# A change to a kernel

A Trainium2 kernel in raw Bass. Each change is traced through the code before it is run; then its result is given, and at the end why.

## The inputs

The reference program's inputs, by name, type and shape:

~~~text
x: float32 [3125, 128]
src: int32 [100000]
dst: int32 [100000]
L0_gnn_kernel: float32 [128, 128]
L0_gnn_kernel_attention: float32 [256, 1]
L1_gnn_Wm1: float32 [256, 256]
L1_gnn_bm1: float32 [256]
L1_gnn_Wm2: float32 [256, 256]
L1_gnn_bm2: float32 [256]
L1_gnn_Wm3: float32 [256, 128]
L1_gnn_bm3: float32 [128]
L1_gnn_Wn1: float32 [256, 256]
L1_gnn_bn1: float32 [256]
L1_gnn_Wn2: float32 [256, 128]
L1_gnn_bn2: float32 [128]
~~~

## The kernel

This version passes the check below. Parts that the changes do not touch are left out, as marked.

~~~python
import concourse.bass as bass
from concourse import mybir
from contextlib import ExitStack
P = 128
N = 3125
D = 128
H = 256
E = 100000
NBLK, BLK = 25, 125
TILES = 784
QROWS, QTILES = 112, 7
REAL_ROWS = E // (QTILES * P)
REST = E - REAL_ROWS * QTILES * P
PAD_DST = N
WIN = 25
SBLK, SW = 5, 625
WM = WIN * SBLK
NWIN = N // WIN
# ... lines 19 to 25 left out
PR = 4
BPT = 4
TURNS_A = (NBLK - 1) // BPT
BANK_BLKS = 3
CH = -(-NBLK // BANK_BLKS)
# ... lines 31 to 41 left out
GROUPS = TILES // GT
GW = 42
# ... lines 44 to 46 left out
NPAD = N + 1 + GW
STEPS = (N + GW) // GW + 1
EPS_ALPHA = 1e-07
EPS_LN = 1e-05
# ... lines 51 to 62 left out
class Counted:
    def __init__(self, ctx, nc, name):
        self.sem = ctx.enter_context(nc.semaphore(name))
        self.n = 0
    def inc(self, instruction, by=1):
# ... lines 68 to 74 stand in the diff
        EL = QTILES * P
        e_src = sb("e_src", [QROWS, EL], i32)
# ... lines 77 to 98 left out
        w_sb = sb("w_sb", [D, D], fp32)
        wT = sb("wT", [D, D], fp32)
        att_sb = sb("att_sb", [D, 2], fp32)
        wk = sb("wk", [D, D + 2], fp32)
        a1b = sb("a1b", [D, P], fp32)
# ... lines 104 to 109 stand in the diff
        keys_read = ctx.enter_context(nc.semaphore("keys_read"))
        loaded = ctx.enter_context(nc.semaphore("loaded"))
        k_turned = ctx.enter_context(nc.semaphore("k_turned"))
        k_copied = ctx.enter_context(nc.semaphore("k_copied"))
        ka_done = ctx.enter_context(nc.semaphore("ka_done"))
        wk_ready = ctx.enter_context(nc.semaphore("wk_ready"))
        x_turned = ctx.enter_context(nc.semaphore("x_turned"))
        x_copied = ctx.enter_context(nc.semaphore("x_copied"))
        h_done = ctx.enter_context(nc.semaphore("h_done"))
# ... lines 119 to 121 left out
        iota_done = ctx.enter_context(nc.semaphore("iota_done"))
# ... lines 123 to 128 left out
        range_back = ctx.enter_context(nc.semaphore("range_back"))
        dst16_ready = ctx.enter_context(nc.semaphore("dst16_ready"))
        dst16_out = ctx.enter_context(nc.semaphore("dst16_out"))
        windows_ready = ctx.enter_context(nc.semaphore("windows_ready"))
        groups_ready = ctx.enter_context(nc.semaphore("groups_ready"))
        tables_out = ctx.enter_context(nc.semaphore("tables_out"))
        tables_back = ctx.enter_context(nc.semaphore("tables_back"))
        passes_done = ctx.enter_context(nc.semaphore("passes_done"))
# ... lines 137 to 142 stand in the diff
            pool.memset(e_src[:, :], 0).then_inc(padded, 1)
            pool.memset(e_dst[:, :], PAD_DST).then_inc(padded, 1)
            pool.memset(onesf[:, :], 1.0).then_inc(iota_done, 1)
            pool.wait_ge(iota_done, 1)
            pool.affine_select(out=T.ident[:, :], in_=onesf[:, :], compare_op=ALU.is_equal, fill=0.0, base=0,
                               pattern=[[-1, P]], channel_multiplier=1).then_inc(iota_done, 1)
            for out, pattern, base, mult in ((up1[:, :], [[1, TILES]], 1, 0), (down[:, :], [[-1, TILES]], TILES, 0),
                                             (edge[:, :], [[WIN, 2]], 0, WIN),
                                             (steps[:, :], [[GW, STEPS]], 0, 0),
                                             (T.iota_n[:, :], [[1, SW + 1]], 0, 0),
                                             (T.iota_m[:, :, :, :], [[WM, WPB], [1, WM + 1], [0, TPT]], 0, 0),
                                             (T.iota_h[:, :, :, :], [[WM, WPB], [1, WM + 1], [0, HEAD]], 0, 0)):
                pool.iota(out, pattern, base=base, channel_multiplier=mult,
                          allow_small_or_imprecise_dtypes=True).then_inc(iota_done, 1)
            pool.memset(ones_n[:, :], 1.0).then_inc(eye_ready, 1)
            pool.wait_ge(eye_ready, 1)
# ... lines 159 to 164 stand in the diff
            for tile, lst in ((e_src, src), (e_dst, dst)):
                sp.dma_start(tile[0:REAL_ROWS, :], lst[0:REAL_ROWS * EL].rearrange("(q n) -> q n", n=EL)).then_inc(edges_in, 16)
                sp.dma_start(tile[REAL_ROWS:REAL_ROWS + 1, 0:REST], lst[REAL_ROWS * EL:E].rearrange("(q n) -> q n", q=1)).then_inc(edges_in, 16)
            sp.dma_start(w_sb[:, :], w0).then_inc(loaded, 16)
            sp.dma_start(att_sb[:, :], att.rearrange("(c f) o -> f (c o)", c=2), allow_slow_non_contiguous=True).then_inc(loaded, 16)
            sp.dma_start(T.x1[:, :, :], x.rearrange("(b n) f -> n b f", b=NBLK)).then_inc(loaded, 16)
# ... lines 171 to 180 left out
            with nc.allow_non_contiguous_dma(reason="a few hundred words"):
                sp.dma_start(scr_win.rearrange("(q c) -> q c", c=1), wtabi[0:NWIN, :], allow_slow_non_contiguous=True).then_inc(tables_out, 16)
            sp.wait_ge(groups_ready, 1)
            sp.dma_start(scr_pass[0, :].rearrange("(q r) -> q r", r=2), gpass[:, :]).then_inc(tables_out, 16)
            sp.dma_start(scr_pass[1, :].rearrange("(q r) -> q r", r=2), gbt[:, 0, :]).then_inc(tables_out, 16)
            sp.wait_ge(tables_out, 48)
            sp.dma_start(T.win_tab[0:1, 0:NWIN], scr_win.rearrange("(o n) -> o n", o=1)).then_inc(tables_back, 16)
            sp.dma_start(prow[0:1, :], scr_pass[0:1, :]).then_inc(tables_back, 16)
            sp.dma_start(T.base_row[0:1, :], scr_pass[1:2, :]).then_inc(tables_back, 16)
# ... lines 190 to 197 stand in the diff
                dve.wait_ge(step_done.sem, step_done.inc(ins))
            dve.wait_ge(edges_in, 64)
            dve.tensor_copy(keys[:, 3, :], e_dst[:, :]).then_inc(keys_ready, 1)
            step(dve.tensor_copy(keys[:, 2, :], e_src[:, :]))
            step(dve.tensor_scalar(e_blk[:, :], keys[:, 2, :], 1678.0, None, ALU.mult))
            step(dve.tensor_single_scalar(e_blk[:, :], e_blk[:, :], 20, ALU.logical_shift_right))
            step(dve.tensor_copy(blkf[:, :], e_blk[:, :]))
            dve.scalar_tensor_tensor(keys[:, 1, :], blkf[:, :], -float(SW), keys[:, 2, :], ALU.mult, ALU.add).then_inc(keys_ready, 1)
# ... lines 206 to 260 left out
        def _(pe):
# ... lines 262 to 291 left out
        def _(act):
            for b in range(NBLK):
                act.wait_ge(x_turned, b + 1)
                act.activation(xT[:, b * BLK:(b + 1) * BLK], psT[1 + b % 3][:, 0:BLK], ACT.Copy).then_inc(x_copied, 1)
            for b in range(NBLK):
                act.wait_ge(h_done, b + 1)
                act.activation(T.hx[:, b + 1, :], psT[b % 4][0:BLK, 0:D + 2], ACT.Copy).then_inc(h_copied, 1)
            for c in range(7):
                n0, n1 = c * 512, min(N, (c + 1) * 512)
                act.wait_ge(s1_done, c + 1)
                act.activation(T.s1r[:, n0:n1], psT[c % 4][:, 0:n1 - n0], ACT.Copy).then_inc(s1_copied, 1)
# ... lines 303 to 321 stand in the diff
        def sem(name):
            return ctx.enter_context(nc.semaphore(name))
        W2 = D + 1
        SWE, WME = SW + 1, WM + 1
        HALF = SWE // 2
        xn = T.x1
        hx, s1r = T.hx, T.s1r
        cnt = sb("cnt", [P, 2, N], fp32)
        pr = sb("pr", [BLK, PR, N], fp32)
# ... lines 331 to 337 left out
        row_at = sb("row_at", [P, 2, GATHERED], i32)
        caps = sb("caps", [BLK, 2], fp32)
# ... lines 340 to 345 stand in the diff
        head_free = sem("head_free")
        row_ready = sem("row_ready")
        apart_ready = sem("apart_ready")
        third_ready = sem("third_ready")
        gathered = [[sem(f"row_in{i}_{k}") for k in range(GATHERED)] for i in range(2)]
# ... lines 351 to 354 left out
        bank_read = sem("bank_read")
# ... lines 356 to 360 left out
        leaky_ready = sem("leaky_ready")
        exp_ready = sem("exp_ready")
# ... lines 363 to 375 stand in the diff
            return range(start, start + BANKS_AT[in_pair]) if v >= 0 else ()
        def blocks(eng, body):
            body(0, -1)
            with eng.Fori(0, TURNS_A, 1) as t:
                t = bounded(t, 0, TURNS_A - 1)
# ... lines 381 to 414 left out
        def _(sp):
            for s in range(2):
                sp.sem_inc(stage_out[s], 16)
            def body(t, v):
                for u in range(WPB):
                    w = (v + 1) * WPB + u
                    if u == 0:
                        sp.wait_ge(prob_ready, (t * BPT + v + 2) * 2)
                        sp.sem_inc(sp_order, 1)
                    sp.wait_ge(bank_read, t * (BPT * WPB) + w + 3)
# ... lines 425 to 435 stand in the diff
            def body(t, v):
                load(t, v, 0, WPB)
                for u in range(WPB):
                    w = (v + 1) * WPB + u
                    first, _ = tiles(u)
                    pool.wait_ge(head_free, t * (BPT * WPB) + w + 1)
                    pool.tensor_copy(row_at[:, w % 2, :], T.n_idx[:, bass.ds(first, GATHERED)]).then_inc(row_ready, 1)
                    pool.wait_ge(row_ready, t * (BPT * WPB) + w + 1)
                    pool.sem_inc(pool_order, 1)
                    for s in range(GATHERED):
# ... lines 446 to 451 stand in the diff
            pe.sem_inc(window_summed, 2)
            pe.sem_inc(ring_free, RING)
            pe.sem_inc(chunk_done, CH)
            def sum_chunk(t, v, c):
                n = (v // 2) * CH + c
                if c in (0, CUT_CH):
                    pe.wait_ge(prob_ready, (t * BPT + 2 * (v // 2)) * 2 + (5 if c == 0 else 6))
                pe.wait_ge(chunk_added, t * (2 * CH) + n + 1)
                first = (v // 2) * 2
                for a, b in enumerate(chunk(c)):
                    for k in range(2):
                        last = pe.matmul(psO[n % 2][0:BLK, a * W2:(a + 1) * W2], pr[:, (first + k) % PR, b * BLK:(b + 1) * BLK],
                                         hx[:, bass.ds(t * BPT + first + k, 1), 0:W2].rearrange("p o w -> p (o w)"), start=(k == 0), stop=(k == 1))
                last.then_inc(chunk_done, 1)
# ... lines 466 to 478 left out
            def tile(n, now, slot, t, v, u):
                bank = psC[((v + 1) * WPB + u) % 2]
                for s in range(TPT):
                    pe.wait_ge(ring_ready[s], now)
                    for k in range(2):
                        last = pe.matmul(bank[0:WME, k, 0:HALF], ring_m[:, bass.ds(slot, 1), :, s].rearrange("p o m -> p (o m)"),
                                         ring_n[:, bass.ds(slot, 1), s, k * HALF:(k + 1) * HALF].rearrange("p o n -> p (o n)"),
                                         start=False, stop=True, skip_group_check=True)
                last.then_inc(ring_free, 1)
            def after(t, v, u):
                w = (v + 1) * WPB + u
                pe.wait_ge(third_ready, t * (BPT * WPB) + w + 2)
                for k in range(2):
                    last = pe.matmul(psC[w % 2][0:WME, k, 0:HALF], head_m[:, w % 2, :, GATHERED], head_n[:, w % 2, GATHERED, k * HALF:(k + 1) * HALF],
# ... lines 493 to 500 stand in the diff
            regs = [act.alloc_register(f"act_win{i}") for i in range(WPB)]
            def apart_of(u, made):
                third = act.snap(act.snap(regs[u % WPB], min_val=0, max_val=PACK * TILES) >> 10, min_val=0, max_val=TILES - 1) + GATHERED
                act.wait_ge(third_ready, made + 1)
                act.activation(apart[:, :], T.iota_n[:, :], ACT.Square, bias=T.edge_keys[:, 1, bass.ds(third, 1)], scale=-1.0).then_inc(apart_ready, 1)
            def third_hot(w, made):
                act.wait_ge(apart_ready, made + 1)
                act.activation(head_n[:, w % 2, GATHERED, :], apart[:, :], ACT.Relu, bias=1.0, scale=-1.0).then_inc(third_ready, 1)
# ... lines 509 to 512 left out
            def body(t, v):
# ... lines 514 to 523 left out
                for u in range(WPB):
# ... lines 525 to 528 left out
                    act.activation(stage[0:WME, w % 2, :].rearrange("p (k n) -> p k n", k=2), psC[w % 2][0:WME, :, 0:HALF], ACT.Copy,
                                   accum_out=T.edges_of[0:WME, bass.ds(t * (BPT * WPB) + w, 1)]).then_inc(bank_read, 1)
                    third_hot(w + 1, made + u)
                    if u == CAP_AT:
                        act.wait_ge(leaky_ready, (t * BPT + v + 2) * 2)
                        act.activation(slot, slot, ACT.Relu, bias=caps[:, 0:1], scale=-1.0).then_inc(capped_ready, 1)
                    if u == EXP_AT:
# ... lines 536 to 543 stand in the diff
                dve.wait_ge(chain.sem, chain.inc(ins))
            dve.memset(caps[:, 0:1], 2.0 * CLIP).then_inc(caps_ready, 1)
            dve.memset(caps[:, 1:2], CLIP).then_inc(caps_ready, 1)
            dve.sem_inc(chunk_added, 2)
            dve.tensor_copy(block_keys[:, 0, :], T.row_keys[:, :, :].rearrange("p c n -> p (c n)")).then_inc(keys_shifted, 1)
            def add_chunk(t, v, c):
                n = (v // 2) * CH + c
                blks = chunk(c)
# ... lines 552 to 587 left out
            def after(t, v, u):
# ... lines 589 to 592 left out
                if u == SHIFT_AT:
                    shift_keys(v)
# ... lines 595 to 603 stand in the diff
                den = T.den[:, blks[0]:blks[-1] + 1]
                step(dve.tensor_scalar(den, acc[:, blks[0]:blks[-1] + 1, D], EPS_ALPHA, None, ALU.add))
                step(dve.reciprocal(den, den))
                for b in blks:
                    last = dve.scalar_tensor_tensor(xn[:, b, :], acc[:, b, 0:D], T.den[:, b:b + 1], xn[:, b, :], ALU.mult, ALU.add)
                step(last)
# ... lines 610 to 777 stand in the diff
        def sb(name, shape, dt):
            return ctx.enter_context(nc.sbuf_tensor(name, shape, dt))
        def sem(name):
            return ctx.enter_context(nc.semaphore(name))
        self.T, self.out = T, out
        self.cuts = [(a * BLK, min(NBLK, a + self.CB) * BLK) for a in range(0, NBLK, self.CB)]
# ... lines 784 to 799 left out
        self.var_ready = sem("var_ready")
        self.std_ready = sem("std_ready")
        self.rows_ready = sem("rows_ready")
        self.out_done = sem("out_done")
        self.chain = Counted(ctx, nc, "chain_u")
    def sync(self, sp):
        T = self.T
        rows = self.out.rearrange("(b n) f -> n b f", b=NBLK)
# ... lines 808 to 811 left out
    def tensor(self, pe):
        T, cuts, psM, psU, psV, msg, u1 = self.T, self.cuts, self.psM, self.psU, self.psV, self.msg, self.u1
# ... lines 814 to 842 left out
    def scalar(self, act):
        T, cuts = self.T, self.cuts
# ... lines 845 to 858 left out
    def vector(self, dve):
        T, cuts, psM, psV = self.T, self.cuts, self.psM, self.psV
        CUTS = len(cuts)
        def step(ins):
            dve.wait_ge(self.chain.sem, self.chain.inc(ins))
        for c in range(CUTS + 4):
            if c < CUTS:
# ... lines 866 to 872 left out
                bs = slice(a // BLK, z // BLK)
# ... lines 874 to 884 left out
            if c >= 4:
                a, z = cuts[c - 4]
                bs = slice(a // BLK, z // BLK)
# ... lines 888 to 892 left out
            if 3 <= c <= CUTS + 2:
                a, z = cuts[c - 3]
                bs = slice(a // BLK, z // BLK)
# ... lines 896 to 907 left out
def messages(nc, T, wm2, bm2, table_a, table_b, scr_dst, bm3, wm3, bn1, wn1, wn2, bn2, out):
    with ExitStack() as ctx:
        def sb(name, shape, dt):
            return ctx.enter_context(nc.sbuf_tensor(name, shape, dt))
        def sem(name):
            return ctx.enter_context(nc.semaphore(name))
# ... lines 914 to 937 left out
        loaded = sem("loaded_m")
# ... lines 939 to 953 left out
        rest_ready = sem("rest_ready_m")
        part2_ready = sem("part2_ready")
        part3_ready = sem("part3_ready")
        bias_ready = sem("bias_ready")
# ... lines 958 to 963 stand in the diff
        block = ctx.enter_context(nc.Block())
# ... lines 965 to 978 left out
        def _(sp):
# ... lines 980 to 990 left out
            def body(n, i, first, last):
                sp.reg_load(regs, T.base_i[0:1, bass.ds(i, GUN)])
                for u in range(GUN):
                    base = sp.snap(regs[u], min_val=0, max_val=N + 1)
# ... lines 995 to 1004 left out
        def _(pool):
            pool.iota(third_i[:, :], [[0, 1]], base=0, channel_multiplier=1).then_inc(setup_done, 1)
            def body(n, i, first, last):
                for u in range(GUN):
                    for k in range(GT):
                        if k % FETCH == 0:
                            pool.wait_ge(idx_ready, (n + u) * (GT // FETCH) + k // FETCH + 1)
                            pool.sem_inc(pool_order, 1)
                        pool.indirect_dma_start(ga[:, u, k, :], None, table_a,
                                                bass.IndirectOffsetOnAxis(ap=idx[:, u, k:k + 1], axis=0)).then_inc(gathered[u][k], 16)
            def end(p):
                pool.wait_ge(tables_next, p + 1)
                pool.sem_inc(pool_order, 1)
            sweeps(pool, None, body, end)
        @block.tensor
        def _(pe):
# ... lines 1021 to 1083 left out
        def _(act):
# ... lines 1085 to 1096 left out
            def part2(n, u, q):
                act.wait_ge(rest_ready, (n + u) * 2 + q + 3)
                act.activation(h2[1][:, u % 2, 2 * q:2 * q + 2, :], rest1[:, u % 2, 2 * q:2 * q + 2, :], ACT.Copy).then_inc(part2_ready, 1)
            def start(n):
                for u in range(GUN):
# ... lines 1102 to 1107 stand in the diff
                    part1(n, u, 0)
                    if not last:
# ... lines 1110 to 1122 left out
        def _(dve):
            def step(ins):
                dve.wait_ge(chain.sem, chain.inc(ins))
# ... lines 1126 to 1164 left out
            def rest(n, u, q):
# ... lines 1166 to 1203 left out
            def end(p):
                dve.wait_ge(agg_added, (p + 1) * GROUPS + 2)
                dve.tensor_scalar(T.edge_keys[:, 3, 0:TILES], T.edge_keys[:, 3, 0:TILES], -float(GW), None, ALU.add).then_inc(sweep_done, 1)
                dve.tensor_scalar(T.neg_base[:, :], T.neg_base[:, :], -float(GW), None, ALU.add).then_inc(sweep_done, 1)
                dve.tensor_scalar(T.base_row[:, :], T.base_row[:, :], float(GW), float(N + 1), ALU.add, ALU.min).then_inc(sweep_done, 1)
                dve.wait_ge(sweep_done, p * 4 + 3)
# ... lines 1210 to 1215 stand in the diff
class Tables:
    pass
def gnn_kernel(nc, x, src, dst, w0, att, wm1, bm1, wm2, bm2, wm3, bm3, wn1, bn1, wn2, bn2, out):
    def dram(name, shape, dt):
        return nc.dram_tensor(name, shape, dt, kind="Internal").ap()
    scr_tile = dram("scr_tile", (2, TILES), fp32)
    scr_dst = dram("scr_dst", (TILES * P,), i16)
    scr_win = dram("scr_win", (NWIN,), i32)
    scr_pass = dram("scr_pass", (2, GROUPS), fp32)
    scr_eye = dram("scr_eye", (SW, SW + 1), bf16)
    table_a = dram("table_a", (N, H), fp32)
    table_b = dram("table_b", (NPAD, 3 * H), bf16)
    with ExitStack() as ctx:
        def sb(name, shape, dt):
            return ctx.enter_context(nc.sbuf_tensor(name, shape, dt))
        T = Tables()
        T.edge_keys = sb("edge_keys", [P, 4, KEYS], fp32)
        T.src_idx = sb("src_idx", [P, TILES], i32)
        T.iota_n = sb("iota_n", [P, SW + 1], i16)
        T.win_tab = sb("win_tab", [1, NWIN + WPB], i32)
        T.base_row = sb("base_row", [1, GROUPS], fp32)
        T.base_i = sb("base_i", [1, GROUPS], i32)
        T.base_all = sb("base_all", [P, GROUPS], fp32)
        T.neg_base = sb("neg_base", [P, GROUPS], fp32)
        T.passes_f = sb("passes_f", [1, 1], fp32)
        T.passes_i = sb("passes_i", [1, 1], i32)
        T.edges_of = sb("edges_of", [P, NWIN], fp32)
        T.ident = sb("ident", [P, P], fp32)
        T.x1 = sb("x1", [BLK, NBLK, D], fp32)
        T.den = sb("den", [BLK, NBLK], fp32)
# ... lines 1246 to 1251 stand in the diff
            T.iota_m = sb_early("iota_m", [P, WPB, WM + 1, TPT], i16)
# ... lines 1253 to 1265 stand in the diff
        T.wa = sb("wa_u", [P, 2, H], fp32)
# ... lines 1267 to 1274 stand in the diff
def kernel(**inputs):
    import numpy as np
# ... lines 1277 to 1288 left out
~~~

## The check

Each version is built for the chip and then run in the instruction-level simulator with its race detector on. The run must end, and the outputs must be finite and agree with the reference within bounds. A version can fail by a data race, a semaphore race, a deadlock, NaN or inf, wrong values, a read of memory that it has not written, or a refusal by the build. The simulator fills memory that was never written with NaN and refuses most reads of bytes that still belong to an earlier tile. The race detector takes semaphore waits and drains, with what follows from them, as order. Queue order serves between TensorE's matmuls and transposes, except in the row-tile case below; on another engine it does not order a compute instruction's write after an earlier compute instruction's read, whatever the distance. It also counts as data races, when nothing orders them, two engines on one PSUM bank and 32-partition quadrant, reads included; two matmuls from different row tiles of one tiling mode into one bank and quadrant; and two Pool instructions in which different Q7 cores both read or both write the same 16 partitions, the cores being counted from each operand's start partition. A wait on an engine's compute instruction covers its earlier compute instructions. Most reads of SBUF or PSUM bytes last written under another tensor's name are refused, padding included.

## Change 1, to the kernel above

~~~diff
--- before.py
+++ after.py
@@ -68,7 +68,7 @@
         instruction.then_inc(self.sem, by)
         self.n += by
         return self.n
-def index_tables(nc, src, dst, x, w0, att, T, scr_tile, scr_dst, scr_win, scr_pass, scr_eye):
+def index_tables(nc, src, dst, x, w0, att, T, scr_tile, scr_dst, scr_win, scr_pass, scr_eye, table_b):
     with ExitStack() as ctx:
         def sb(name, shape, dt):
             return ctx.enter_context(nc.sbuf_tensor(name, shape, dt))
@@ -104,6 +104,7 @@
         xT = sb("xT", [D, N], fp32)
         ones_n = sb("ones_n", [BLK, SW + 1], bf16)
         eye = sb("eye", [BLK, SBLK, SW + 1], bf16)
+        zpad = sb("zpad", [NPAD - N, 3 * H], bf16)
         KB = 3
         psK = [ctx.enter_context(nc.psum_tensor(f"psK{i}", [P, 512], fp32)) for i in range(KB)]
         psT = [ctx.enter_context(nc.psum_tensor(f"psT{i}", [P, 512], fp32)) for i in range(4)]
@@ -137,6 +138,8 @@
         step_done = Counted(ctx, nc, "step_done")
         eye_ready = ctx.enter_context(nc.semaphore("eye_ready"))
         eye_out = ctx.enter_context(nc.semaphore("eye_out"))
+        zpad_ready = ctx.enter_context(nc.semaphore("zpad_ready"))
+        zpad_out = ctx.enter_context(nc.semaphore("zpad_out"))
         block = ctx.enter_context(nc.Block())
         @block.gpsimd
         def _(pool):
@@ -159,6 +162,7 @@
             for k in range(SBLK):
                 pool.affine_select(out=eye[:, k, :], in_=ones_n[:, :], compare_op=ALU.is_equal, fill=0.0, base=k * BLK,
                                    pattern=[[-1, SW + 1]], channel_multiplier=1).then_inc(eye_ready, 1)
+            pool.memset(zpad[:, :], 0.0).then_inc(zpad_ready, 1)
         @block.sync
         def _(sp):
             sp.wait_ge(padded, 2)
@@ -190,8 +194,11 @@
             sp.dma_start(T.base_all[:, :], scr_pass[1:2, :].broadcast_to([P, GROUPS])).then_inc(tables_back, 16)
             sp.wait_ge(eye_ready, 1 + SBLK)
             sp.dma_start(scr_eye.rearrange("(k p) n -> p k n", p=BLK), eye[:, :, :]).then_inc(eye_out, 16)
+            sp.wait_ge(zpad_ready, 1)
+            sp.dma_start(table_b[N:NPAD, :], zpad[:, :]).then_inc(zpad_out, 16)
             sp.wait_ge(eye_out, 16)
             sp.wait_ge(dst16_out, 16)
+            sp.wait_ge(zpad_out, 16)
         @block.vector
         def _(dve):
             def step(ins):
@@ -303,19 +310,7 @@
             act.activation(T.s2_low[:, :], T.hx[:, 1:NBLK + 1, D + 1], ACT.Copy, bias=CLIP, scale=SLOPE)
             act.activation(T.s2_up[:, :], T.hx[:, 1:NBLK + 1, D + 1], ACT.Copy, bias=CLIP)
             act.activation(T.hx[:, :, D:D + 1], onesf[0:BLK, 0:NBLK + 1].rearrange("p (b o) -> p b o", o=1), ACT.Copy)
-def layernorm(dve, step, T, rows, moments_ready, std_ready, cuts, cut_ready):
-    for b in range(NBLK):
-        last = dve.bn_aggr(T.mv[:, b, :], T.stats[:, b, :])
-    step(last)
-    step(dve.tensor_scalar(T.den[:, :], T.mv[:, :, 1], EPS_LN, None, ALU.add))
-    dve.sem_inc(moments_ready, 1)
-    dve.wait_ge(std_ready, 1)
-    step(dve.reciprocal(T.den[:, :], T.std[:, :]))
-    for a, z in cuts:
-        for b in range(a // BLK, z // BLK):
-            last = dve.tensor_scalar(rows[:, b, :], rows[:, b, :], T.mv[:, b, 0:1], T.den[:, b:b + 1], ALU.subtract, ALU.mult)
-        last.then_inc(cut_ready, 1)
-def attention(nc, T, scr_eye):
+def attention(nc, T, scr_eye, wm1, bm1, table_a, table_b):
     with ExitStack() as ctx:
         def sb(name, shape, dt):
             return ctx.enter_context(nc.sbuf_tensor(name, shape, dt))
@@ -340,6 +335,22 @@
         stage = sb("stage", [P, 2, SWE], fp32)
         psC = [ctx.enter_context(nc.psum_tensor(f"psC{i}", [P, 2, 512], fp32)) for i in range(2)]
         psO = [ctx.enter_context(nc.psum_tensor(f"psO{i}", [P, 512], fp32)) for i in range(2)]
+        psX = ctx.enter_context(nc.psum_tensor("psX", [P, 512], fp32))
+        psD = ctx.enter_context(nc.psum_tensor("psD", [P, 512], fp32))
+        NB = 3
+        PAIRS = -(-NBLK // 2)
+        DM = 4
+        DCUTS = -(-WIN // DM)
+        ones = sb("ones_t", [WIN, P], fp32)
+        mask = sb("mask", [P, WIN], fp32)
+        node_has = sb("node_has", [WIN, NWIN], fp32)
+        node_inv = sb("node_inv", [WIN, NWIN], fp32)
+        spread = pr[0:WIN, 2, :].rearrange("p (m w) -> p m w", m=WIN)
+        a_st = pr[:, 3, 0:NB * 2 * H].rearrange("p (s b h) -> p s b h", s=NB, b=2)
+        rest = pr[:, 3, NB * 2 * H:2 * NB * 2 * H].rearrange("p (s b h) -> p s b h", s=NB, b=2)
+        b_st = cnt[0:BLK, 1, 0:NB * 3 * H].bitcast(bf16).rearrange("p (s b c h) -> p s b c h", s=NB, b=2, c=3)
+        w = cnt[:, 1, NB * 3 * H:NB * 3 * H + 2 * H]
+        b1 = cnt[:, 1, NB * 3 * H + 2 * H:NB * 3 * H + 3 * H]
         cleared = sem("cleared")
         caps_ready = sem("caps_ready")
         head_ready = sem("head_ready")
@@ -363,13 +374,33 @@
         prob_ready = sem("prob_ready")
         chunk_done = sem("chunk_done")
         chunk_added = sem("chunk_added")
-        moments_ready = sem("moments_ready")
-        std_ready = sem("std_ready")
+        loaded = sem("loaded_t")
+        mask_ready = sem("mask_ready")
+        nodes_summed = sem("nodes_summed")
+        spread_ready = sem("spread_ready")
+        edges_summed = sem("edges_summed")
+        edges_read = sem("edges_read")
+        var_ready = sem("var_ready_a")
+        std_ready = sem("std_ready_a")
         rows_ready = sem("rows_ready_a")
+        x_turned = sem("x_turned_t")
+        x_copied = sem("x_copied_t")
+        ab_done = sem("ab_done")
+        a_ready = sem("a_ready")
+        part_ready = [sem(f"part_ready{i}") for i in range(3)]
+        rest_ready = [sem(f"rest_ready{i}") for i in range(2)]
+        a_out = [sem(f"a_out{i}") for i in range(NB)]
+        b_out = [sem(f"b_out{i}") for i in range(NB)]
         chain = Counted(ctx, nc, "chain_a")
         block = ctx.enter_context(nc.Block())
         def chunk(c):
             return list(range(c * BANK_BLKS, min(NBLK, (c + 1) * BANK_BLKS)))
+        def pair(g):
+            return list(range(2 * g, min(NBLK, 2 * g + 2)))
+        def pairs_of(c):
+            return [g for g in range(PAIRS) if 0 <= c < CH and pair(g)[-1] // BANK_BLKS == c]
+        def some_nodes(c):
+            return c * DM, min(WIN, (c + 1) * DM)
         def chunks_at(v, u):
             in_pair = (v % 2) * WPB + u
             start = sum(BANKS_AT[:in_pair])
@@ -425,11 +456,34 @@
                     sp.sem_inc(sp_order, 1)
                     sp.dma_start(cnt[u * WIN:(u + 1) * WIN, (v + 1) % 2, :], stage[0:WM, w % 2, 0:SW]).then_inc(stage_out[w % 2], 16)
             blocks(sp, body)
+            sp.wait_ge(prob_ready, 4 + 2 * (NBLK - 1))
+            sp.dma_start(w.rearrange("p (c h) -> p c h", c=2), wm1.rearrange("(c f) h -> f c h", c=2)).then_inc(loaded, 16)
+            sp.dma_start(b1, bm1.rearrange("(o h) -> o h", o=1).broadcast_to([P, H])).then_inc(loaded, 16)
+            for g in range(PAIRS):
+                blks = pair(g)
+                rows = slice(blks[0] * BLK, (blks[-1] + 1) * BLK)
+                sp.wait_ge(a_ready, g + 1)
+                sp.dma_start(table_a[rows, :].rearrange("(b p) h -> p b h", p=BLK), a_st[:, g % NB, 0:len(blks), :]).then_inc(a_out[g % NB], 16)
+                sp.wait_ge(part_ready[2], g + 1)
+                sp.dma_start(table_b[rows, :].rearrange("(b p) h -> p b h", p=BLK),
+                             b_st[:, g % NB, 0:len(blks), :, :].rearrange("p b c h -> p b (c h)")).then_inc(b_out[g % NB], 16)
+            for s in range(NB):
+                stores = (PAIRS - 1 - s) // NB + 1
+                sp.wait_ge(a_out[s], 16 * stores)
+                sp.wait_ge(b_out[s], 16 * stores)
         @block.gpsimd
         def _(pool):
             pool.memset(pr[:, 0, :], 0.0).then_inc(cleared, 1)
             pool.memset(hx[:, 0, :], 0.0).then_inc(cleared, 1)
             pool.memset(acc[:, :, :], 0.0).then_inc(cleared, 1)
+            pool.memset(ones[:, :], 1.0).then_inc(mask_ready, 1)
+            pool.memset(mask[:, :], 1.0).then_inc(mask_ready, 1)
+            pool.wait_ge(mask_ready, 2)
+            pool.affine_select(out=mask[:, :], in_=mask[:, :], compare_op=ALU.is_ge, fill=0.0, base=0,
+                               pattern=[[-SBLK, WIN]], channel_multiplier=1).then_inc(mask_ready, 1)
+            pool.wait_ge(mask_ready, 3)
+            pool.affine_select(out=mask[:, :], in_=mask[:, :], compare_op=ALU.is_ge, fill=0.0, base=SBLK - 1,
+                               pattern=[[SBLK, WIN]], channel_multiplier=-1).then_inc(mask_ready, 1)
             pool.wait_ge(cleared, 3)
             pool.sem_inc(prob_ready, 4)
             load, tiles = window_loads(pool, "pool")
@@ -446,6 +500,14 @@
                         pool.indirect_dma_start(head_n[:, w % 2, s, :], None, scr_eye,
                                                 bass.IndirectOffsetOnAxis(ap=row_at[:, w % 2, s:s + 1], axis=0)).then_inc(gathered[w % 2][s], 16)
             blocks(pool, body)
+            pool.wait_ge(chunk_done, CH + TURNS_A * 2 * CH)
+            pool.wait_ge(spread_ready, 4)
+            pool.tensor_tensor(spread, node_inv[:, :].rearrange("p (o w) -> p o w", o=1).broadcast_to([WIN, WIN, NWIN]),
+                               T.ident[0:WIN, 0:WIN].rearrange("p (m o) -> p m o", o=1).broadcast_to([WIN, WIN, NWIN]), ALU.mult).then_inc(spread_ready, 1)
+            for g in range(PAIRS):
+                s, i = g % NB, len(pair(g))
+                pool.wait_ge(part_ready[1], g + 1)
+                pool.tensor_tensor(rest[:, s, 0:i, :], rest[:, s, 0:i, :], b_st[:, s, 0:i, 1, :], ALU.subtract).then_inc(rest_ready[1], 1)
         @block.tensor
         def _(pe):
             pe.sem_inc(head_free, 2)
@@ -493,8 +555,38 @@
                                      start=False, stop=True, skip_group_check=True)
                 last.then_inc(window_summed, 1)
             blocks(pe, windows(pe, "pe", head, tile, after))
+            pe.wait_ge(mask_ready, 4)
+            pe.wait_ge(bank_read, NWIN + 2)
+            pe.matmul(psD[0:WIN, 0:NWIN], mask[0:WM, :], T.edges_of[0:WM, :], start=True, stop=True).then_inc(nodes_summed, 1)
+            for c in range(2):
+                sum_chunk(TURNS_A, 0, c)
+            pe.wait_ge(loaded, 32)
             for c in range(CH):
-                sum_chunk(TURNS_A, 0, c)
+                if c + 2 < CH:
+                    sum_chunk(TURNS_A, 0, c + 2)
+                pe.wait_ge(rows_ready, c + 1)
+                if c >= 1:
+                    pe.wait_ge(x_copied, c)
+                for a, b in enumerate(chunk(c)):
+                    last = pe.transpose(psX[:, a * BLK:(a + 1) * BLK], xn[:, b, :], T.ident[0:BLK, 0:BLK])
+                last.then_inc(x_turned, 1)
+                pe.wait_ge(x_copied, c + 1)
+                for g in pairs_of(c):
+                    if g >= 2:
+                        pe.wait_ge(rest_ready[0], g - 1)
+                    for i, b in enumerate(pair(g)):
+                        for h in range(2):
+                            last = pe.matmul(psC[g % 2][0:BLK, h, i * H:(i + 1) * H], T.x1T[:, b * BLK:(b + 1) * BLK], w[:, h * H:(h + 1) * H],
+                                             start=True, stop=True, skip_group_check=True)
+                    last.then_inc(ab_done, 1)
+                if c < DCUTS:
+                    a, z = some_nodes(c)
+                    if c == 0:
+                        pe.wait_ge(spread_ready, 5)
+                    else:
+                        pe.wait_ge(edges_read, c)
+                    pe.matmul(psD[:, 0:(z - a) * NWIN], ones[:, :], spread[:, a:z, :].rearrange("p m w -> p (m w)"),
+                              start=True, stop=True).then_inc(edges_summed, 1)
         @block.scalar
         def _(act):
             act.sem_inc(bank_read, 2)
@@ -536,8 +628,34 @@
                         act.wait_ge(capped_ready, t * BPT + v + 2)
                         act.activation(slot, slot, ACT.Exp, bias=caps[:, 1:2], scale=-1.0).then_inc(exp_ready, 1)
             blocks(act, body)
-            act.wait_ge(moments_ready, 1)
-            act.activation(T.std[:, :], T.den[:, :], ACT.Sqrt).then_inc(std_ready, 1)
+            for c in range(CH + 3):
+                for g in pairs_of(c - 3):
+                    s, i = g % NB, len(pair(g))
+                    act.wait_ge(rest_ready[1], g + 1)
+                    act.activation(b_st[:, s, 0:i, 2, :], rest[:, s, 0:i, :], ACT.Copy).then_inc(part_ready[2], 1)
+                if c < CH:
+                    bs = slice(chunk(c)[0], chunk(c)[-1] + 1)
+                    act.wait_ge(var_ready, c + 1)
+                    act.activation(T.std[:, bs], T.den[:, bs], ACT.Sqrt).then_inc(std_ready, 1)
+                if 1 <= c <= CH:
+                    a, z = chunk(c - 1)[0] * BLK, (chunk(c - 1)[-1] + 1) * BLK
+                    act.wait_ge(x_turned, c)
+                    act.activation(T.x1T[:, a:z], psX[:, 0:z - a], ACT.Copy).then_inc(x_copied, 1)
+                if 1 <= c <= DCUTS:
+                    a, z = some_nodes(c - 1)
+                    act.wait_ge(edges_summed, c)
+                    act.activation(T.inv.rearrange("p (w m) -> p m w", m=WIN)[:, a:z, :],
+                                   psD[:, 0:(z - a) * NWIN].rearrange("p (m w) -> p m w", w=NWIN), ACT.Copy).then_inc(edges_read, 1)
+                for g in pairs_of(c - 2):
+                    s, i = g % NB, len(pair(g))
+                    act.wait_ge(rest_ready[0], g + 1)
+                    act.activation(b_st[:, s, 0:i, 1, :], rest[:, s, 0:i, :], ACT.Copy).then_inc(part_ready[1], 1)
+                for g in pairs_of(c - 1):
+                    s, i = g % NB, len(pair(g))
+                    act.wait_ge(ab_done, g + 1)
+                    if g >= NB:
+                        act.wait_ge(b_out[s], 16 * (g // NB))
+                    act.activation(b_st[:, s, 0:i, 0, :], psC[g % 2][0:BLK, 1, 0:i * H].rearrange("p (b h) -> p b h", h=H), ACT.Copy).then_inc(part_ready[0], 1)
         @block.vector
         def _(dve):
             def step(ins):
@@ -595,9 +713,16 @@
                 for c in chunks_at(v, u):
                     add_chunk(t, v, c)
             blocks(dve, windows(dve, "dve", head, tile, after))
+            dve.wait_ge(nodes_summed, 1)
+            dve.tensor_scalar(node_has[:, :], psD[0:WIN, 0:NWIN], 1.0, None, ALU.min).then_inc(spread_ready, 1)
+            dve.tensor_scalar(node_inv[:, :], psD[0:WIN, 0:NWIN], 1.0, None, ALU.max).then_inc(spread_ready, 1)
+            dve.wait_ge(spread_ready, 2)
+            dve.reciprocal(node_inv[:, :], node_inv[:, :]).then_inc(spread_ready, 1)
+            dve.wait_ge(spread_ready, 3)
+            dve.tensor_tensor(node_inv[:, :], node_inv[:, :], node_has[:, :], ALU.mult).then_inc(spread_ready, 1)
             for part in range(2):
                 weigh(TURNS_A, 0, part)
-            for c in range(CH):
+            def sums(c):
                 add_chunk(TURNS_A, 0, c)
                 dve.wait_ge(chunk_added, 2 * TURNS_A * CH + c + 3)
                 blks = chunk(c)
@@ -610,168 +735,36 @@
                 for b in blks:
                     last = dve.bn_stats(T.stats[:, b, :], xn[:, b, :])
                 step(last)
-            layernorm(dve, step, T, xn, moments_ready, std_ready, [(0, N)], rows_ready)
-def node_tables(nc, T, wm1, bm1, table_a, table_b):
-    with ExitStack() as ctx:
-        def sb(name, shape, dt):
-            return ctx.enter_context(nc.sbuf_tensor(name, shape, dt))
-        def sem(name):
-            return ctx.enter_context(nc.semaphore(name))
-        NB = 4
-        PAIRS = -(-NBLK // 2)
-        DM = 4
-        w = sb("wm1_sb", [D, 2, H], fp32)
-        b1 = sb("bm1_sb", [P, H], fp32)
-        a_st = sb("a_st", [BLK, NB, 2, H], fp32)
-        rest = sb("rest", [BLK, NB, 2, 2, H], fp32)
-        b_st = sb("b_st", [BLK, NB, 2, 3, H], bf16)
-        zpad = sb("zpad", [NPAD - N, 3 * H], bf16)
-        psX = [ctx.enter_context(nc.psum_tensor(f"psX{i}", [P, 512], fp32)) for i in range(2)]
-        psN = [ctx.enter_context(nc.psum_tensor(f"psN{i}", [P, 2, 2, H], fp32)) for i in range(2)]
-        psD = [ctx.enter_context(nc.psum_tensor(f"psD{i}", [P, DM, NWIN], fp32)) for i in range(2)]
-        ones = sb("ones_t", [P, P], fp32)
-        mask = sb("mask", [P, WIN], fp32)
-        spread = sb("spread", [WIN, WIN, NWIN], fp32)
-        node_inv = sb("node_inv", [WIN, NWIN], fp32)
-        node_has = sb("node_has", [WIN, NWIN], fp32)
-        loaded = sem("loaded_t")
-        x_turned = sem("x_turned_t")
-        x_copied = sem("x_copied_t")
-        ab_done = sem("ab_done")
-        part_ready = [sem(f"part_ready{i}") for i in range(3)]
-        rest_ready = [sem(f"rest_ready{i}") for i in range(2)]
-        a_ready = sem("a_ready")
-        zpad_ready = sem("zpad_ready")
-        mask_ready = sem("mask_ready")
-        nodes_summed = sem("nodes_summed")
-        spread_ready = sem("spread_ready")
-        edges_summed = sem("edges_summed")
-        edges_read = sem("edges_read")
-        a_out = [sem(f"a_out{i}") for i in range(NB)]
-        b_out = [sem(f"b_out{i}") for i in range(NB)]
-        z_out = sem("z_out")
-        block = ctx.enter_context(nc.Block())
-        def pair(g):
-            return list(range(2 * g, min(NBLK, 2 * g + 2)))
-        @block.sync
-        def _(sp):
-            sp.dma_start(w[:, :, :], wm1.rearrange("(c f) h -> f c h", c=2)).then_inc(loaded, 16)
-            sp.dma_start(b1[:, :], bm1.rearrange("(o h) -> o h", o=1).broadcast_to([P, H])).then_inc(loaded, 16)
-            sp.wait_ge(zpad_ready, 1)
-            sp.dma_start(table_b[N:NPAD, :], zpad[:, :]).then_inc(z_out, 16)
-            for g in range(PAIRS):
-                blks = pair(g)
-                rows = slice(blks[0] * BLK, (blks[-1] + 1) * BLK)
-                sp.wait_ge(a_ready, g + 1)
-                sp.dma_start(table_a[rows, :].rearrange("(b p) h -> p b h", p=BLK), a_st[:, g % NB, 0:len(blks), :]).then_inc(a_out[g % NB], 16)
-                sp.wait_ge(part_ready[2], g + 1)
-                sp.dma_start(table_b[rows, :].rearrange("(b p) h -> p b h", p=BLK),
-                             b_st[:, g % NB, 0:len(blks), :, :].rearrange("p b c h -> p b (c h)")).then_inc(b_out[g % NB], 16)
-            sp.wait_ge(z_out, 16)
-            for s in range(NB):
-                stores = (PAIRS - 1 - s) // NB + 1
-                sp.wait_ge(a_out[s], 16 * stores)
-                sp.wait_ge(b_out[s], 16 * stores)
-        @block.gpsimd
-        def _(pool):
-            pool.memset(ones[:, :], 1.0).then_inc(mask_ready, 1)
-            pool.memset(T.agg[:, :, :], 0.0)
-            pool.wait_ge(mask_ready, 1)
-            pool.affine_select(out=mask[:, :], in_=ones[:, 0:WIN], compare_op=ALU.is_ge, fill=0.0, base=0,
-                               pattern=[[-SBLK, WIN]], channel_multiplier=1).then_inc(mask_ready, 1)
-            pool.wait_ge(mask_ready, 2)
-            pool.affine_select(out=mask[:, :], in_=mask[:, :], compare_op=ALU.is_ge, fill=0.0, base=SBLK - 1,
-                               pattern=[[SBLK, WIN]], channel_multiplier=-1).then_inc(mask_ready, 1)
-        def some_nodes(c):
-            return c * DM, min(WIN, (c + 1) * DM)
-        def tables(pe, g):
-            pe.wait_ge(x_copied, pair(g)[-1] + 1)
-            if g >= 2:
-                pe.wait_ge(rest_ready[0], g - 1)
-            for i, b in enumerate(pair(g)):
-                last = pe.matmul(psN[g % 2][0:BLK, i, :, :].rearrange("p c h -> p (c h)"), T.x1T[:, b * BLK:(b + 1) * BLK],
-                                 w[:, :, :].rearrange("p c h -> p (c h)"), start=True, stop=True)
-            last.then_inc(ab_done, 1)
-        def spread_edges(pe, c):
-            a, z = some_nodes(c)
-            if c == 0:
-                pe.wait_ge(spread_ready, 5)
-            if c >= 2:
-                pe.wait_ge(edges_read, c - 1)
-            pe.matmul(psD[c % 2][:, 0:z - a, :].rearrange("p m w -> p (m w)"), ones[0:WIN, :],
-                      spread[:, a:z, :].rearrange("p m w -> p (m w)"), start=True, stop=True).then_inc(edges_summed, 1)
-        @block.tensor
-        def _(pe):
-            pe.wait_ge(mask_ready, 3)
-            pe.matmul(psD[0][0:WIN, 0, :], mask[0:WM, :], T.edges_of[0:WM, :], start=True, stop=True).then_inc(nodes_summed, 1)
-            pe.wait_ge(loaded, 32)
-            for g in range(PAIRS + 1):
-                if g < PAIRS:
-                    for b in pair(g):
-                        if b >= 2:
-                            pe.wait_ge(x_copied, b - 1)
-                        pe.transpose(psX[b % 2][:, 0:BLK], T.x1[:, b, :], T.ident[0:BLK, 0:BLK]).then_inc(x_turned, 1)
-                if g >= 1:
-                    tables(pe, g - 1)
-                if g % 2 == 1:
-                    spread_edges(pe, g // 2)
-        @block.scalar
-        def _(act):
-            for g in range(PAIRS + 3):
-                if g < PAIRS:
-                    for b in pair(g):
-                        act.wait_ge(x_turned, b + 1)
-                        act.activation(T.x1T[:, b * BLK:(b + 1) * BLK], psX[b % 2][:, 0:BLK], ACT.Copy).then_inc(x_copied, 1)
-                for k in range(3):
-                    n = g - 1 - k
-                    if not 0 <= n < PAIRS:
-                        continue
-                    s, i = n % NB, len(pair(n))
-                    if k == 0:
-                        act.wait_ge(a_ready, n + 1)
-                        if n >= NB:
-                            act.wait_ge(b_out[s], 16 * (n // NB))
-                        source = psN[n % 2][0:BLK, 0:i, 1, :]
-                    else:
-                        act.wait_ge(rest_ready[k - 1], n + 1)
-                        source = rest[:, s, 0:i, k - 1, :]
-                    act.activation(b_st[:, s, 0:i, k, :], source, ACT.Copy).then_inc(part_ready[k], 1)
-                if g % 2 == 0 and 2 <= g <= PAIRS + 1:
-                    c = g // 2 - 1
-                    a, z = some_nodes(c)
-                    act.wait_ge(edges_summed, c + 1)
-                    act.activation(T.inv[:, :].rearrange("p (w m) -> p m w", m=WIN)[:, a:z, :], psD[c % 2][:, 0:z - a, :], ACT.Copy).then_inc(edges_read, 1)
-        @block.vector
-        def _(dve):
-            dve.memset(zpad[:, :], 0.0).then_inc(zpad_ready, 1)
-            dve.wait_ge(nodes_summed, 1)
-            dve.tensor_scalar(node_has[:, :], psD[0][0:WIN, 0, :], 1.0, None, ALU.min).then_inc(spread_ready, 1)
-            dve.tensor_scalar(node_inv[:, :], psD[0][0:WIN, 0, :], 1.0, None, ALU.max).then_inc(spread_ready, 1)
-            dve.wait_ge(spread_ready, 2)
-            dve.reciprocal(node_inv[:, :], node_inv[:, :]).then_inc(spread_ready, 1)
-            dve.wait_ge(spread_ready, 3)
-            dve.tensor_tensor(node_inv[:, :], node_inv[:, :], node_has[:, :], ALU.mult).then_inc(spread_ready, 1)
-            dve.wait_ge(spread_ready, 4)
-            dve.tensor_tensor(spread[:, :, :], node_inv[:, :].rearrange("p (o w) -> p o w", o=1).broadcast_to([WIN, WIN, NWIN]),
-                              T.ident[0:WIN, 0:WIN].rearrange("p (m o) -> p m o", o=1).broadcast_to([WIN, WIN, NWIN]), ALU.mult).then_inc(spread_ready, 1)
-            dve.wait_ge(loaded, 32)
-            for g in range(PAIRS + 1):
-                if g < PAIRS:
-                    s, i = g % NB, len(pair(g))
-                    dve.wait_ge(ab_done, g + 1)
-                    if g >= NB:
-                        dve.wait_ge(a_out[s], 16 * (g // NB))
-                    dve.tensor_tensor(a_st[:, s, 0:i, :], psN[g % 2][0:BLK, 0:i, 0, :],
-                                      b1[0:BLK, :].rearrange("p (o h) -> p o h", o=1).broadcast_to([BLK, i, H]), ALU.add).then_inc(a_ready, 1)
-                    dve.wait_ge(part_ready[0], g + 1)
-                    if g >= NB:
-                        dve.wait_ge(part_ready[2], g - NB + 1)
-                    dve.tensor_tensor(rest[:, s, 0:i, 0, :], psN[g % 2][0:BLK, 0:i, 1, :], b_st[:, s, 0:i, 0, :], ALU.subtract).then_inc(rest_ready[0], 1)
-                if g >= 1:
-                    n = g - 1
-                    s, i = n % NB, len(pair(n))
-                    dve.wait_ge(part_ready[1], n + 1)
-                    dve.tensor_tensor(rest[:, s, 0:i, 1, :], rest[:, s, 0:i, 0, :], b_st[:, s, 0:i, 1, :], ALU.subtract).then_inc(rest_ready[1], 1)
+                for b in blks:
+                    last = dve.bn_aggr(T.mv[:, b, :], T.stats[:, b, :])
+                step(last)
+                dve.tensor_scalar(den, T.mv[:, blks[0]:blks[-1] + 1, 1], EPS_LN, None, ALU.add).then_inc(var_ready, 1)
+            def normalise(c):
+                blks = chunk(c)
+                dve.wait_ge(std_ready, c + 1)
+                den = T.den[:, blks[0]:blks[-1] + 1]
+                step(dve.reciprocal(den, T.std[:, blks[0]:blks[-1] + 1]))
+                for b in blks:
+                    last = dve.tensor_scalar(xn[:, b, :], xn[:, b, :], T.mv[:, b, 0:1], T.den[:, b:b + 1], ALU.subtract, ALU.mult)
+                last.then_inc(rows_ready, 1)
+            def tables(g):
+                s, i = g % NB, len(pair(g))
+                dve.wait_ge(ab_done, g + 1)
+                if g >= NB:
+                    dve.wait_ge(a_out[s], 16 * (g // NB))
+                dve.tensor_tensor(a_st[:, s, 0:i, :], psC[g % 2][0:BLK, 0, 0:i * H].rearrange("p (b h) -> p b h", h=H),
+                                  b1[0:BLK, :].rearrange("p (o h) -> p o h", o=1).broadcast_to([BLK, i, H]), ALU.add).then_inc(a_ready, 1)
+                dve.wait_ge(part_ready[0], g + 1)
+                if g >= NB:
+                    dve.wait_ge(part_ready[2], g - NB + 1)
+                dve.tensor_tensor(rest[:, s, 0:i, :], psC[g % 2][0:BLK, 1, 0:i * H].rearrange("p (b h) -> p b h", h=H), b_st[:, s, 0:i, 0, :], ALU.subtract).then_inc(rest_ready[0], 1)
+            for c in range(CH + 2):
+                if c < CH:
+                    sums(c)
+                if 1 <= c <= CH:
+                    normalise(c - 1)
+                for g in pairs_of(c - 2):
+                    tables(g)
 class Update:
     CB = 4
     def __init__(self, nc, ctx, T, out, ps1, ps2, psA):
@@ -958,6 +951,7 @@
         chain = Counted(ctx, nc, "chain_m")
         agg_summed = sem("agg_summed")
         agg_added = sem("agg_added")
+        agg_cleared = sem("agg_cleared")
         sweep_done = sem("sweep_done")
         tables_next = sem("tables_next")
         update = Update(nc, ctx, T, out, ps1, ps2, psA)
@@ -1102,6 +1096,8 @@
                     for k in range(0, GT, FETCH):
                         act.activation(idx[:, u, k:k + FETCH], T.src_idx[:, u * GT + k:u * GT + k + FETCH], ACT.Copy).then_inc(idx_ready, 1)
                 high(n, 0)
+            agg_flat = T.agg[:, :, :].rearrange("p k n -> p (k n)")
+            act.activation(agg_flat, T.ident[:, 0:1].broadcast_to([P, 2 * NPAD]), ACT.Copy, scale=0.0).then_inc(agg_cleared, 1)
             def body(n, i, first, last):
                 for u in range(GUN):
                     act.wait_ge(agg_summed, n + u + 1)
@@ -1210,6 +1206,7 @@
                 dve.tensor_copy(T.base_i[:, :], T.base_row[:, :]).then_inc(sweep_done, 1)
                 dve.wait_ge(sweep_done, p * 4 + 4)
                 dve.sem_inc(tables_next, 1)
+            dve.wait_ge(agg_cleared, 1)
             sweeps(dve, start, body, end)
             dve.wait_ge(later_in, 96)
             update.vector(dve)
@@ -1246,6 +1243,9 @@
         T.std = sb("std", [BLK, NBLK], fp32)
         T.stats = sb("stats", [BLK, NBLK, 6], fp32)
         T.mv = sb("mv", [BLK, NBLK, 2], fp32)
+        T.x1T = sb("x1T", [D, N], fp32)
+        T.hx_inv = sb("hx_inv", [P, N + 2 * (D + 2)], fp32)
+        T.inv = T.hx_inv[:, 0:N]
         with ExitStack() as early:
             def sb_early(name, shape, dt):
                 return early.enter_context(nc.sbuf_tensor(name, shape, dt))
@@ -1253,13 +1253,12 @@
             T.iota_h = sb_early("iota_h", [P, WPB, WM + 1, HEAD], i16)
             T.n_idx = sb_early("n_idx", [P, KEYS], i32)
             T.row_keys = sb_early("row_keys", [P, 2, KEYS], i16)
-            T.hx = sb_early("hx", [BLK, NBLK + 1, D + 2], fp32)
-            T.s1r = sb_early("s1r", [P, N], fp32)
+            T.hx = T.hx_inv[0:BLK, N - (NBLK - 1) * (D + 2):N + 2 * (D + 2)].rearrange("p (b w) -> p b w", w=D + 2)
+            T.s1r = T.x1T
             T.s2_low = sb_early("s2_low", [BLK, NBLK], fp32)
             T.s2_up = sb_early("s2_up", [BLK, NBLK], fp32)
-            index_tables(nc, src, dst, x, w0, att, T, scr_tile, scr_dst, scr_win, scr_pass, scr_eye)
-            attention(nc, T, scr_eye)
-        T.x1T = sb("x1T", [D, N], fp32)
+            index_tables(nc, src, dst, x, w0, att, T, scr_tile, scr_dst, scr_win, scr_pass, scr_eye, table_b)
+            attention(nc, T, scr_eye, wm1, bm1, table_a, table_b)
         T.agg = sb("agg", [P, 2, NPAD], fp32)
         T.w3 = sb("w3_u", [P, 2, D], fp32)
         T.b3 = sb("b3_u", [D, 1], fp32)
@@ -1267,8 +1266,6 @@
         T.ba = sb("ba_u", [P, 2], fp32)
         T.wb = sb("wb_u", [P, 2, D], fp32)
         T.bb = sb("bb_u", [P, D], fp32)
-        T.inv = sb("inv", [P, N], fp32)
-        node_tables(nc, T, wm1, bm1, table_a, table_b)
         messages(nc, T, wm2, bm2, table_a, table_b, scr_dst, bm3, wm3, bn1, wn1, wn2, bn2, out)
 _INS = ["x", "src", "dst", "L0_gnn_kernel", "L0_gnn_kernel_attention", "L1_gnn_Wm1", "L1_gnn_bm1", "L1_gnn_Wm2",
         "L1_gnn_bm2", "L1_gnn_Wm3", "L1_gnn_bm3", "L1_gnn_Wn1", "L1_gnn_bn1", "L1_gnn_Wn2", "L1_gnn_bn2"]
~~~

### Trace

1. The hunks in order.
- `index_tables` gains `table_b`, the tile `zpad` [43, 768] bf16 and the semaphores `zpad_ready` and `zpad_out`. Pool clears `zpad`, and SP stores it to `table_b[N:NPAD]`.
- `layernorm` is removed, and `attention` gains `wm1, bm1, table_a, table_b`.
- New PSUM tensors `psX` and `psD`. New tiles `ones`, `mask`, `node_has`, `node_inv`. Views `spread`, `a_st`, `rest` lie in `pr`, and `b_st`, `w`, `b1` lie in `cnt[:, 1, :]`.
- New semaphores for the table work.
- SP loads `w` and `b1` and stores the tables. Pool builds `mask` and `spread` and does the second subtraction.
- PE, ACT and DVE tails interleave chunk sums, normalisation, transposes, table matmuls into `psC` and degree matmuls into `psD`.
- `node_tables` is removed. `T.agg` is now cleared by ACT in `messages` under `agg_cleared`.
- `T.s1r` aliases `T.x1T`. `T.hx` and `T.inv` share `hx_inv`.

2. Constants and space. CH = 9, TURNS_A = 6, PAIRS = 13, DCUTS = 7, NWIN = 125, WM = 125, and WPB = 5 follows from 25 blocks giving 125 windows. PSUM holds `psC` 2 × 2 banks, `psO` 2, `psX` 1 and `psD` 1, which is 8 of 8 banks. Any further PSUM tensor would be in left-out lines. The SBUF total cannot be formed. Growth is `hx_inv` at 13540 bytes against 13520 for `hx`, plus about 1.6 KB of small tiles and 1536 bytes of `zpad`.

3. View bounds. `a_st` takes columns 0 to 1536 of `pr[:, 3]` and `rest` takes 1536 to 3072, both under 3125. `b_st` is 2304 fp32, which is 4608 bf16 = 3 × 2 × 3 × 256. `w` ends at 2816 and `b1` at 3072. `T.hx` starts at 3125 − 24 × 130 = 5 and ends at 3385, which is 26 × 130 columns. Slot 25 is columns 3255 to 3385 and slot 24 is 3125 to 3255, so neither overlaps `T.inv`.

4. Are `w` and `b1` loaded over live counts? `cnt` slot is `(v + 1) % 2`. The last block (t = 5, v = 3) uses slot 0, and the block before uses slot 1. SP waits `prob_ready >= 52`: 4 from Pool plus two per weighed block, so 24 blocks have been weighed, including the last reader of slot 1. The body of `weigh` is left out. On the printed counts the load is ordered after that read.

5. Is `spread` (slot 2 of `pr`) or `a_st` (slot 3) written while PE still reads it? `pe.sem_inc(chunk_done, CH)` gives 9, and the loop adds 6 × 18, so Pool's wait for 117 covers every loop `sum_chunk`. The tail `sum_chunk(6, 0, c)` has `first = 0` and reads slots 0 and 1 only, with `hx` slots 24 and 25. DVE writes `a_st` after `ab_done`, a later PE instruction, so the old reads are covered. ACT's writes of `T.inv` follow `edges_summed`, also later on PE than the loop reads of `hx` slots 0 to 23.

6. `T.x1T` over `T.s1r`. ACT writes `x1T` after `x_turned`, which follows `rows_ready`, a DVE increment issued after both final `weigh` calls. A wait on a DVE instruction covers its earlier ones, so DVE reads of `s1r` are ordered. The tensor name is the same for both uses.

7. `psD` and `psX`. The first matmul waits `bank_read >= 127` (2 + 125 windows), which covers `edges_of`. DVE reads `psD` after `nodes_summed`. PE's cut 0 waits `spread_ready >= 5`, and cut c waits `edges_read >= c`. Transposes of chunk c wait `x_copied >= c`, and ACT waits `x_turned`. Both banks alternate strictly between two engines.

8. `psC` in the table matmuls. `psC[g % 2][0:BLK, h, ...]` puts the A half in bank h = 0 and the B half in bank h = 1. DVE alone reads h = 0. ACT reads h = 1 first, and DVE reads it after `part_ready[0] >= g + 1`. PE rewrites at g + 2 after `rest_ready[0] >= g + 1`. Each matmul has `start=True, stop=True` on its own columns. The Trainium skill's page PSUM — Partial Sum Buffer says the flag clears bits, not data, so i = 1 leaves the i = 0 result intact. The window use of `psC` ended with `bank_read >= 127`.

9. Slot reuse with NB = 3. DVE overwrites `rest[s]` after `part_ready[2] >= g − 2`, which follows Pool's in-place subtraction. Pool waits `part_ready[1]`, the ACT read of `rest`. ACT rewrites `b_st[s]` after `b_out[s]`, and DVE rewrites `a_st[s]` after `a_out[s]`. All Pool operands here start at partition 0. These orders hold.

10. Can the tails all make progress? `pairs_of` gives c0: [0], c1: [1, 2], c2: [3], c3: [4, 5], c4: [6], c5: [7, 8], c6: [9], c7: [10, 11], c8: [12].
- PE iteration c issues `sum_chunk(c + 2)`, which waits for chunk c to be added (DVE iteration c), then waits `rows_ready >= c + 1` (DVE iteration c + 1, before its `tables`).
- PE iteration 1 does g = 1 and then g = 2, which needs `rest_ready[0] >= 1`. That is `tables(0)` in DVE iteration 2, after `normalise(1)`, needing `part_ready[0] >= 1` from ACT iteration 1. This is met.
- ACT iteration 2 does sqrt(2), copy of chunk 1, then `edges_summed >= 2`, issued at the end of PE iteration 1 after g = 2. `tables(0)` does not depend on ACT iteration 2 beyond `std_ready >= 2` from iteration 1, so it is met. ACT then finishes part 0 of g = 1 and 2.
- PE iteration 2, g = 3 needs `rest_ready[0] >= 2`, from `tables(1)` in DVE iteration 3, after `normalise(2)`. `sums(3)` needs `sum_chunk(3)` from PE iteration 1. This is met.

11. The middle trips.
- ACT iteration 3 does part 2 of g = 0, sqrt(3), copy of chunk 2, `edges_summed >= 3`, part 1 of g = 1 and 2, then part 0 of g = 3 with `b_out[0] >= 16`. SP needs `part_ready[2] >= 1`, given at the head of that iteration.
- PE iteration 3: g = 4 needs `rest_ready[0] >= 3` from DVE iteration 3, and g = 5 needs 4, from `tables(3)` in DVE iteration 4. That needs part 0 of g = 3 and `part_ready[2] >= 1`, both from ACT iteration 3.
- ACT iteration 4 does part 2 of g = 1 and 2 first, then at its end part 0 of g = 4 and 5 with `b_out[1]` and `b_out[2]` at 16. SP's earlier wait `a_ready >= 3` is met.
- ACT iteration 5: part 2 of g = 3, then part 0 of g = 6 needs the store of g = 3. Part 2 of pair g − 3 always precedes part 0 of g.
- The last: ACT iteration 11 does part 2 of g = 12. SP expects 5, 4 and 4 stores. No cycle appears.

12. Same-engine neighbours. In `sums(c)` the first write of `T.den` follows the `chunk_added` wait. ACT's sqrt reads `den` after `var_ready`, and DVE overwrites it after `std_ready`. `bn_stats` is stepped before `normalise` writes `xn`. The `mask` chain on Pool waits at 2 and 3, each after all earlier increments. `spread_ready` is waited at each value in turn.

13. `zpad` and `T.agg`. The `zpad` store waits `zpad_ready`, and SP waits `zpad_out` before the block ends. ACT writes all of `agg` as 0 × `ident[:, 0]`, a finite value, and DVE waits `agg_cleared` before its sweeps. The 2 × 3168 elements are written under the name `agg`. `T.inv` is fully written: 25 m × 125 w on 128 partitions.

14. Weighing. No printed line shows a certain fault. The open risks are a build refusal over the broadcast operands on Pool and ACT or over SBUF space, and readers of `cnt` or `hx` in left-out lines. The riskiest new access is the DMA into `cnt[:, 1, :]`, closed by `sp.wait_ge(prob_ready, 4 + 2 * (NBLK - 1))`. The version is expected to pass.

Verdict before the run: it passes the check (chance of passing: 66 in 100).

### Result

The version passed the check. It also gave the right result on a Trainium2 chip.

## Why change 1 passed

A near version failed with a data race:

~~~text
PsumBankConflict: PSUM bank conflict (core 0): Activation READ(psC0) and the earlier DVE READ(psC0) both use PSUM bank 0, partitions 0-31, and nothing orders them: the earlier instruction is DVE instruction #1347 and engine Activation is only synchronized with DVE instructions through #1329.
Prior Instruction I-6769 : DVE TensorTensor wait:S[ab_done]>=1 out=[dt.float32@pr_set+9375:[[12500, 125], [1, 512]]] in=[dt.float32@psC0_set:[[1024, 125], [512, 2], [1, 256]], dt.float32@cnt_set+5941:[[6250, 125], [0, 2], [1, 256]]] op=AluOpType.add  update:S[a_ready]++1
[cut]
~~~

From that version to this one:

~~~diff
--- before.py
+++ after.py
@@ -576,5 +576,7 @@
                         pe.wait_ge(rest_ready[0], g - 1)
                     for i, b in enumerate(pair(g)):
-                        last = pe.matmul(psC[g % 2][0:BLK, i, :], T.x1T[:, b * BLK:(b + 1) * BLK], w, start=True, stop=True)
+                        for h in range(2):
+                            last = pe.matmul(psC[g % 2][0:BLK, h, i * H:(i + 1) * H], T.x1T[:, b * BLK:(b + 1) * BLK], w[:, h * H:(h + 1) * H],
+                                             start=True, stop=True, skip_group_check=True)
                     last.then_inc(ab_done, 1)
                 if c < DCUTS:
@@ -654,5 +656,5 @@
                     if g >= NB:
                         act.wait_ge(b_out[s], 16 * (g // NB))
-                    act.activation(b_st[:, s, 0:i, 0, :], psC[g % 2][0:BLK, 0:i, H:2 * H], ACT.Copy).then_inc(part_ready[0], 1)
+                    act.activation(b_st[:, s, 0:i, 0, :], psC[g % 2][0:BLK, 1, 0:i * H].rearrange("p (b h) -> p b h", h=H), ACT.Copy).then_inc(part_ready[0], 1)
         @block.vector
         def _(dve):
@@ -751,10 +753,10 @@
                 if g >= NB:
                     dve.wait_ge(a_out[s], 16 * (g // NB))
-                dve.tensor_tensor(a_st[:, s, 0:i, :], psC[g % 2][0:BLK, 0:i, 0:H],
+                dve.tensor_tensor(a_st[:, s, 0:i, :], psC[g % 2][0:BLK, 0, 0:i * H].rearrange("p (b h) -> p b h", h=H),
                                   b1[0:BLK, :].rearrange("p (o h) -> p o h", o=1).broadcast_to([BLK, i, H]), ALU.add).then_inc(a_ready, 1)
                 dve.wait_ge(part_ready[0], g + 1)
                 if g >= NB:
                     dve.wait_ge(part_ready[2], g - NB + 1)
-                dve.tensor_tensor(rest[:, s, 0:i, :], psC[g % 2][0:BLK, 0:i, H:2 * H], b_st[:, s, 0:i, 0, :], ALU.subtract).then_inc(rest_ready[0], 1)
+                dve.tensor_tensor(rest[:, s, 0:i, :], psC[g % 2][0:BLK, 1, 0:i * H].rearrange("p (b h) -> p b h", h=H), b_st[:, s, 0:i, 0, :], ALU.subtract).then_inc(rest_ready[0], 1)
             for c in range(CH + 2):
                 if c < CH:
~~~

The weak place is `psC` in the table phase. DVE's add into `a_st` and ACT's copy into `b_st[:, s, 0:i, 0, :]` both wait on `ab_done` for the matmul result, and neither waits for the other. The deciding rule is stated in the check and in the Trainium skill's page PSUM — Partial Sum Buffer: two engines must not use one bank and quadrant at once, reads and disjoint columns included.

In the near version, `psC[g % 2][0:BLK, i, :]` put both halves of a block into one bank. The message shows I-6769, the DVE add, reading `[512, 2], [1, 256]` of `psC0`, so both banks, and an unordered Activation read of bank 0. That read is likely the copy from `0:i, H:2 * H`. The removed `node_tables` had the same mixed layout in `psN`, and `act.wait_ge(a_ready, n + 1)` protected it.

This version writes `psC[g % 2][0:BLK, h, i * H:(i + 1) * H]`. The add reads `h = 0` and ACT reads `h = 1`. DVE reaches `h = 1` only after `dve.wait_ge(part_ready[0], g + 1)`, and PE rewrites after `pe.wait_ge(rest_ready[0], g - 1)`. The near version on a chip: not run.

The trace in hindsight. Step 8 decided it, with one bank per half and the `part_ready[0]` wait. Step 14 ranked the DMA into `cnt[:, 1, :]` as riskiest, while the near failure lay in `psC`.

Step 7, "alternate strictly between two engines", is false for `psD`: PE writes it, and both DVE and ACT read it, three engines. Step 12, "waited at each value in turn", is false: `spread_ready` is waited at 2, 3, 4 and 5, not at 1.

Step 4 rested on the left-out `weigh`, and step 2 inferred WPB. The result settles the doubts over SBUF space and the broadcast operands, and no race was reported on `cnt` or `hx`.

To carry over. When a phase is merged into another block and ScalarE and VectorE both read one matmul result after the same semaphore, map each read to its PSUM bank and list the waits that the removed block had between them. Each shared bank and quadrant needs a wait between the two readers, even for disjoint columns.
